# A change to a kernel

A Trainium2 kernel in Tile. Each change is traced through the code before it is run; then its result is given, and at the end why.

## The inputs

The reference program's inputs, by name, type and shape:

~~~text
L0_attn_u: float32 [8, 512, 256]
L0_attn_in_proj_w: float32 [1552, 256]
L0_attn_conv_w: float32 [1024, 1, 4]
L0_attn_conv_b: float32 [1024]
L0_attn_dt_bias: float32 [8]
L0_attn_A_log: float32 [8]
L0_attn_D: float32 [8]
L0_attn_fc_D_w: float32 [8, 512]
L0_attn_norm_w: float32 [512]
L0_attn_out_proj_w: float32 [256, 512]
L0_ffn_Wr: float32 [256, 8]
L0_ffn_br: float32 [8]
L0_ffn_W1: float32 [8, 256, 1024]
L0_ffn_b1: float32 [8, 1024]
L0_ffn_W2: float32 [8, 1024, 256]
L0_ffn_b2: float32 [8, 256]
L1_attn_Wq: float32 [256, 256]
L1_attn_Wk: float32 [256, 256]
L1_attn_Wv: float32 [256, 256]
L1_attn_Wo: float32 [256, 256]
L1_attn_W_down_kv: float32 [256, 64]
L1_attn_W_up_k: float32 [64, 256]
L1_attn_W_up_v: float32 [64, 256]
L1_ffn_router_w: float32 [8, 256]
L1_ffn_router_b: float32 [8]
L1_ffn_experts_inter: float32 [7, 256, 1024]
L1_ffn_experts_out: float32 [7, 1024, 256]
~~~

## The kernel

This version passes the check below. Parts that the changes do not touch are left out, as marked.

~~~python
import itertools
from contextlib import ExitStack
import concourse.bass as bass
import concourse.tile as tile
from concourse import mybir
from concourse._compat import with_exitstack
from concourse.masks import make_identity
FP = mybir.dt.float32
I32 = mybir.dt.int32
AF = mybir.ActivationFunctionType
ALU = mybir.AluOpType
AX = mybir.AxisListType
PSUM = bass.MemoryType.PSUM
DRAM = bass.MemoryType.DRAM
P = 128
B, S, DM = 8, 512, 256
NT = B * S
NTILE = NT // P
TPB = S // P
KC = DM // P
EPS = 1e-5
DI, NH, HD, DS = 512, 8, 64, 128
# ... lines 23 to 25 left out
NE, FF = 8, 1024
FC = FF // P
NBLK = (NT + NE * (P - 1)) // P
CAP = NT // NE
NE1 = NE - 1
NSLOT1 = NE1 * CAP
HALF = CAP // 2
DW = DM + 2 * NE
AH, AD, DL = 16, 16, 64
VW = AH * (AD + 1) + 16
# ... lines 36 to 43 left out
def tile_kernel(ctx: ExitStack, tc: tile.TileContext, t, out: bass.AP):
    nc = tc.nc
    V, A, G, T, Y = nc.vector, nc.scalar, nc.gpsimd, nc.tensor, nc.sync
    const = ctx.enter_context(tc.tile_pool(name="const", bufs=1))
    dram = ctx.enter_context(tc.tile_pool(name="dram", bufs=1, space=DRAM))
    def ctile(name, shape, dtype=FP, pool=None):
        return (pool or const).tile(shape, dtype, name=name, tag=name)
    def load(name, shape, pool=None):
        w = ctile("w_" + name, shape, pool=pool)
        Y.dma_start(out=w, in_=t[name])
        return w
    ident = ctile("ident", [P, P])
    make_identity(nc, ident)
    ones = ctile("ones", [P, P])
    G.memset(ones, 1.0)
    def triangle(name, op, cm, step):
        m = ctile(name, [P, P])
        G.affine_select(out=m, in_=ones, pattern=[[step, P]], compare_op=op, fill=0.0, base=0, channel_multiplier=cm)
# ... lines 62 to 66 left out
    pidx = ctile("pidx", [P, 1])
    G.iota(pidx, pattern=[[0, 1]], base=0, channel_multiplier=1, allow_small_or_imprecise_dtypes=True)
    iota_e = ctile("iota_e", [P, NE])
    G.iota(iota_e, pattern=[[1, NE]], base=-NE, channel_multiplier=0, allow_small_or_imprecise_dtypes=True)
    iota_t = ctile("iota_t", [P, NTILE])
    G.iota(iota_t, pattern=[[P, NTILE]], base=0, channel_multiplier=0, allow_small_or_imprecise_dtypes=True)
    zero = ctile("zero", [P, DW])
    G.memset(zero, 0.0)
    xd0 = dram.tile([NBLK * P, DM], FP, name="xd0", tag="xd0")
    yd0 = dram.tile([NBLK * P, DM], FP, name="yd0", tag="yd0")
    xd1 = dram.tile([NSLOT1, DW], FP, name="xd1", tag="xd1")
    x1 = dram.tile([NT + P, DM], FP, name="x1", tag="x1")
    xtd = dram.tile([B, P, KC, S], FP, name="xtd", tag="xtd")
    exd = dram.tile([4, P, P], FP, name="exd", tag="exd")
    EDGE = P // NH
    fdd = dram.tile([B, NH, S], FP, name="fdd", tag="fdd")
    xn1 = dram.tile([NT, DM], FP, name="xn1", tag="xn1")
    xtd1 = dram.tile([B, P, KC, S], FP, name="xtd1", tag="xtd1")
    def rows_of(src, b):
        return src[b * S : (b + 1) * S, :].rearrange("(c p) d -> p c d", p=P)
    def clear(dst, rows, lo, hi):
        n = rows // P
# ... lines 89 to 92 left out
    def norm_and_project(x_of, xn, xT_of, w_proj, n_proj, proj, pool, bank):
        for b in range(B):
# ... lines 95 to 107 left out
            xT = xT_of(b)
            for k in range(KC):
# ... lines 110 to 112 left out
                A.copy(xT[:, k, :], tp)
            pp = bank("pp", [P, TPB, n_proj], 1)
            for c in range(TPB):
                for k in range(KC):
                    T.matmul(
                        pp[:, c, :], xT[:, k, c * P : (c + 1) * P], w_proj[:, k, :],
# ... lines 119 to 159 left out
    def ranks(pool, bank, mask, hold):
        flat = mask.rearrange("p t e -> p (t e)")
        both = bank("both", [P, 2, NTILE * NE], 1)
        T.matmul(both[:, 0, :], row_lt, flat, start=True, stop=True)
        T.matmul(both[:, 1, :], ones, flat, start=True, stop=True)
# ... lines 165 to 169 left out
        while sh < NTILE:
# ... lines 171 to 174 left out
            sh *= 2
        rank = pool.tile(E3, FP, name="rk_r", tag="rk_r")
        V.tensor_tensor(rank, cum, total, ALU.subtract)
        V.tensor_tensor(rank, rank, pre, ALU.add)
        n = pool.tile([P, NE], FP, name="rk_n", tag="rk_n")
        V.tensor_copy(n, cum[:, NTILE - 1, :])
        return rank, n
    def slots_of(pool, oh, where, tag):
        pick = pool.tile(E3, FP, name="so_p", tag="so_p")
        V.tensor_tensor(pick, oh, where, ALU.mult)
# ... lines 185 to 195 stand in the diff
            for o in range(KC):
                ps = bank(n + "p", [P, S])
                if n == "q":
                    for k in range(KC):
                        T.matmul(
                            ps, w_q[:, k, o * P : (o + 1) * P], xT[:, k, :], start=(k == 0), stop=(k == KC - 1)
# ... lines 202 to 220 stand in the diff
    m2 = l0.enter_context(tc.tile_pool(name="m2", bufs=2))
    mp = l0.enter_context(tc.tile_pool(name="mp", bufs=1, space=PSUM))
    xs = ctx.enter_context(ExitStack())
    xn = xs.enter_context(tc.tile_pool(name="x0", bufs=1, side="right")).tile(
        [P, NTILE, DM], FP, name="xn0", tag="xn0"
    )
    r0 = ExitStack()
    r0p = r0.enter_context(tc.tile_pool(name="r0", bufs=2))
    r0b = r0.enter_context(tc.tile_pool(name="r0b", bufs=1))
    us = {}
    def ask(b):
        us[b] = m1.tile([P, TPB, DM], FP, name="u", tag="u", bufs=2)
        Y.dma_start(out=us[b], in_=rows_of(t["u"], b))
    ask(0)
    w_small = load("w_small", [P, KC, 2 * NH + NE], l0c)
    ask(1)
    dt_bias = load("dt_bias", [P, 2 * NH], l0c)
    a_log = load("a_log", [P, 2 * NH], l0c)
    br = load("br", [P, NE], l0c)
    conv_w = load("conv_w", [P, NXBC, 4], l0c)
    conv_b = load("conv_b", [P, NXBC], l0c)
    d_rep = load("d_rep", [P, HC], l0c)
    d_col = load("d_col", [NH, 1], l0c)
    fcd = load("fcd", [P, HC, 32], l0c)
    norm_w = load("norm_w", [P, HC], l0c)
    w_in = ctile("w_in", [P, KC, 2 * P * HC + NXBC * P - DI], pool=l0c)
    w_out = ctile("w_out", [P, HC, DM], pool=l0c)
    V.tensor_scalar(conv_w, conv_w, 0.5, None, ALU.mult)
    V.tensor_scalar(conv_b, conv_b, 0.5, None, ALU.mult)
    share = ctile("share", [P, 1], pool=l0c)
    G.memset(share, 1.0 / (32 * DI))
    LOW, MSK = (row_gt, row_lt), (row_le, row_ge)
    TRI = [l0c.tile([P, HP2], FP, name=f"half{d}", tag=f"half{d}") for d in range(2)]
    for d in range(2):
        for q in range(2):
            r = slice(q * HP2, (q + 1) * HP2)
            G.tensor_copy(TRI[d][r, :], MSK[d][r, r])
    pick = ctile("pick", [P, NH], pool=l0c)
# ... lines 259 to 265 left out
    gate = ctile("gate", [P, NTILE])
    slot0 = ctile("slot0", [P, NTILE], I32)
# ... lines 268 to 271 left out
    def bank(name, shape, tag="gen"):
        return mp.tile(shape, FP, name=name, tag=("e", "s")[tag] if isinstance(tag, int) else tag, bufs=2)
    def row(name):
        return m2.tile([P, S], FP, name=name, tag="row", bufs=8)
    proj = r0b.tile([P, NTILE, 2 * NH + NE], FP, name="proj0", tag="proj0")
    def steps():
        pool, big = r0p, r0b
        xTs = {}
        def keep(b):
            Y.dma_start(out=xtd[b], in_=xTs[b])
        def x_of(b):
# ... lines 283 to 286 left out
            n = NBLK // B + 1
            clear(xd0, NBLK * P, b * n, min(NBLK, (b + 1) * n))
            if b == 3:
                Y.dma_start(out=w_in, in_=t["w_in"])
            if b == 5:
                Y.dma_start(out=w_out, in_=t["w_out"])
            return us[b]
        def xT_of(b):
            xTs[b] = m2.tile([P, KC, S], FP, name="xT", tag="xT")
            return xTs[b]
        norm_and_project(x_of, xn, xT_of, w_small, 2 * NH + NE, proj, pool, bank)
        keep(B - 1)
# ... lines 299 to 301 left out
        A.activation(u, u, AF.Exp, scale=-1.0)
# ... lines 303 to 317 left out
        for d in range(2):
            of = slice(d * NH, (d + 1) * NH)
            V.tensor_tensor(da[:, d], dt[:, :, of], bc(ea[:, of], 1, [P, NTILE, NH]), ALU.mult)
    def route0():
        big = r0b
        _, pr = softmax_experts(big, proj[:, :, 2 * NH :], br)
# ... lines 324 to 349 left out
        G.iota(iota_b, pattern=[[1, NBLK]], base=0, channel_multiplier=0, allow_small_or_imprecise_dtypes=True)
# ... lines 351 to 358 left out
        for i in range(NTILE):
            one = G.indirect_dma_start(
# ... lines 361 to 363 left out
            for other in sent:
                tc.declare_no_dep(one.ins, other.ins, reason="rows go to slots of their own")
            sent.append(one)
            if i % 2:
                yield
    def decays():
# ... lines 370 to 377 left out
        for d in range(2):
            r = slice(d * HP2, (d + 1) * HP2)
# ... lines 380 to 384 left out
    def edges():
# ... lines 386 to 394 left out
        Y.dma_start(out=exd.rearrange("g p l -> p g l"), in_=e8)
    steps()
    l1c = tl = w_r = rb = w_q = w_o = w_uk = w_uv = w_kv = band = slot1 = iota_n = proj1 = vt0 = qk0 = r1b = noop = None
# ... lines 398 to 400 left out
    with ExitStack() as es:
        p1, p2, psum = m1, m2, mp
# ... lines 403 to 407 left out
        def fetch(j, *names):
            if j < NBLK:
                for name in names:
                    n, bufs = {"xd": (DM, 3), "w1": (KC * FF, 2), "w2": (FC * DM, 2), "b12": (FC + DM, 2)}[name]
                    w = held[name, j] = e2.tile([P, n], FP, name=name, tag=name, bufs=bufs)
                    if name == "xd":
                        Y.dma_start(out=w, in_=xd0[j * P : (j + 1) * P, :])
                    else:
                        G.indirect_dma_start(
# ... lines 417 to 420 left out
        def blocks():
            nonlocal e2
            r0.close()
            xs.close()
            e2 = es.enter_context(tc.tile_pool(name="e2", bufs=2, side="right"))
            def turned(j):
                xd = held.pop(("xd", j))
# ... lines 428 to 431 left out
                A.copy(xdT, tp)
# ... lines 433 to 439 left out
            for j in range(NBLK):
                xdT, (w1, w2, b12) = nxt, (held.pop((name, j)) for name in ("w1", "w2", "b12"))
                hT = [e2.tile([P, FC // 2, P], FP, name="hT", tag="hT", bufs=2) for _ in range(2)]
                for half in range(2):
                    hp = bank("h_ps", [P, FC // 2, P], "e")
                    for i in range(FC // 2):
                        f = half * FC // 2 + i
# ... lines 447 to 451 left out
                    for i in range(FC // 2):
                        f = half * FC // 2 + i
# ... lines 454 to 464 left out
                for f in range(FC):
                    T.matmul(
                        yp, hT[f // 4][:, f % 4, :], w2[:, f * DM : (f + 1) * DM], start=(f == 0), stop=(f == FC - 1)
# ... lines 468 to 472 left out
                V.tensor_tensor(yo, yp, b12[:, FC:], ALU.add)
                Y.dma_start(out=yd0[j * P : (j + 1) * P, :], in_=yo)
# ... lines 475 to 477 left out
        def late():
            asked = {}
            def ask(b, c):
                if c == 0:
                    x = tl.tile([P, TPB, DM], FP, name="xr", tag="xr", bufs=2)
                    Y.dma_start(out=x, in_=rows_of(x1, b))
                    asked[b] = (x, [])
                yg = tl.tile([P, DM], FP, name="yg", tag="yg", bufs=8)
                asked[b][1].append(yg)
                G.indirect_dma_start(
# ... lines 488 to 491 left out
            yield from second_weights()
            shape = [P, TPB]
            for b in range(B):
                while batch_done <= b:
                    yield
                if b not in asked:
                    for c in range(TPB):
                        ask(b, c)
                        if b < B - 1 or c == TPB - 1:
                            yield
                x, yg = asked[b]
                def ahead(c):
                    if (b + 1 in asked) if c else (b + 1 < B and batch_done > b + 1):
                        ask(b + 1, c)
                mv = tl.tile([P, TPB, 2], FP, name="mv1", tag="mv1", bufs=2)
                for c in range(TPB):
                    i = b * TPB + c
                    V.scalar_tensor_tensor(x[:, c, :], yg[c], gate[:, i : i + 1], x[:, c, :], ALU.mult, ALU.add)
                    st = tl.tile([P, 6], FP, name="st1", tag="st1", bufs=4)
                    V.bn_stats(st, x[:, c, :])
                    V.bn_aggr(mv[:, c, :], st)
                    if c == 1:
                        ahead(0)
                        yield
                ve = tl.tile(shape, FP, name="ve1", tag="ve1")
                V.tensor_scalar(ve, mv[:, :, 1], EPS, None, ALU.add)
                ahead(1)
                yield
                Y.dma_start(out=rows_of(x1, b), in_=x)
                sq = root(tl, ve, shape)
                ahead(2)
                yield
                rs = newton(tl, ve, sq, shape)
                xn = tl.tile([P, TPB, DM], FP, name="xn", tag="xn")
                for c in range(TPB):
                    V.tensor_scalar(xn[:, c, :], x[:, c, :], mv[:, c, 0:1], rs[:, c : c + 1], ALU.subtract, ALU.mult)
                ahead(3)
                yield
                Y.dma_start(out=rows_of(xn1, b), in_=xn)
                xT = tl.tile([P, KC, S], FP, name="xT1", tag="xT1")
                for k in range(KC):
                    tp = late_bank("tp1", [P, S])
                    for c in range(TPB):
                        T.transpose(tp[:, c * P : (c + 1) * P], xn[:, c, k * P : (k + 1) * P], ident)
                    A.copy(xT[:, k, :], tp)
                    yield
                Y.dma_start(out=xtd1[b], in_=xT)
                pp = late_bank("pp1", [P, TPB, NE])
                for c in range(TPB):
                    for k in range(KC):
                        T.matmul(
                            pp[:, c, :], xT[:, k, c * P : (c + 1) * P], w_r[:, k, :],
                            start=(k == 0), stop=(k == KC - 1),
                        )
# ... lines 546 to 553 stand in the diff
                    )
        def second_weights():
            nonlocal l1c, tl, w_r, rb, w_q, w_o, w_uk, w_uv, w_kv, band, slot1, iota_n, proj1, vt0, qk0
            es.close()
            l1c = ctx.enter_context(tc.tile_pool(name="l1c", bufs=1, side="right"))
            tl = tls.enter_context(tc.tile_pool(name="tl", bufs=1, side="right"))
            w_r = load("w_r", [P, KC, NE], l1c)
# ... lines 561 to 577 stand in the diff
                band, pattern=[[1, NBAND]], base=P - S, channel_multiplier=-1, allow_small_or_imprecise_dtypes=True
            )
            w_kv = ctile("w_kv", [P, KC, DL], pool=l1c)
            both = tl.tile([P, 2, KC, DM], FP, name="w_kt", tag="xr", bufs=2)
            Y.dma_start(out=both[:, 0], in_=t["w_kt"])
            Y.dma_start(out=both[:, 1], in_=t["w_vt"])
            w_dn = ctile("w_dn", [P, KC, DL], pool=tl)
            Y.dma_start(out=w_dn, in_=t["w_dn"])
            yield
            A.activation(band, band, AF.Abs)
            A.activation(band, band, AF.Exp, scale=-DECAY)
            V.tensor_tensor(both[:, 0], both[:, 0], both[:, 1], ALU.add)
            yield
            wp = bank("wp", [P, KC, DL], "e")
# ... lines 592 to 597 left out
            V.tensor_copy(w_kv, wp)
            yield
        def chain(parts):
            def piece():
                part, *args = parts.pop(0)
# ... lines 603 to 605 left out
        class Batch:
            def __init__(self, b):
                self.b = b
            def load(self):
                self.xT = p2.tile([P, KC, S], FP, name="xT", tag="xT")
                Y.dma_start(out=self.xT, in_=xtd[self.b])
            def project(self, o):
                pj = bank("pj", [P, S])
                for k in range(KC):
                    T.matmul(
                        pj, w_in[:, k, o * P : (o + 1) * P], self.xT[:, k, :], start=(k == 0), stop=(k == KC - 1)
                    )
                return pj
            def conv(self, q, out_):
                pj = self.project(HC + q)
# ... lines 621 to 631 left out
            def x_part(self, q):
                if q == 0:
                    self.x = p1.tile([P, HC, S], FP, name="x", tag="x")
                return self.conv(q, self.x[:, q, :])
            def bc_part(self, q):
                if q == 0:
                    self.bc = p2.tile([P, NXBC - HC, S], FP, name="bc", tag="bc")
                return self.conv(HC + q, self.bc[:, q, :])
            def skip(self):
# ... lines 641 to 644 left out
                A.copy(four, fp)
                def rest():
# ... lines 647 to 650 left out
                    Y.dma_start(out=fdd[self.b], in_=fd[:NH, :])
                return rest
            def ask(self, k):
                if k == 0:
                    self.fr = {}
                self.fr[k] = p2.tile([P, S], FP, name="fr", tag="fr")
                for i in range(2):
                    Y.dma_start(
                        out=self.fr[k][HD * i : HD * (i + 1), :], in_=bc(fdd[self.b, 2 * k + i, :], 0, [HD, S])
                    )
            def start(self):
                self.yT = p2.tile([P, HC, S], FP, name="yT", tag="yT")
# ... lines 663 to 666 left out
                def second(k):
                    y, x = self.yT[:, k, :], self.x[:, k, :]
                    for to, of in ((slice(1, S), slice(0, S - 1)), (slice(0, S - 1), slice(1, S))):
                        V.scalar_tensor_tensor(y[:, to], x[:, of], d_rep[:, k : k + 1], y[:, to], ALU.mult, ALU.add)
                return chain([(p, k) for k in range(HC) for p in (first, second)])
            def tokens(self, c):
                if c == 0:
                    self.xdt, self.b_tok = {}, {}
                i, cols = self.b * TPB + c, slice(c * P, (c + 1) * P)
# ... lines 676 to 679 left out
                A.copy(xt, xp)
                for d in range(2):
                    xdt = self.xdt[c, d] = p2.tile([P, DI], FP, name="xdt", tag="xdt", bufs=8)
                    G.tensor_tensor(heads(xdt), heads(xt), bc(dt[:, i, d * NH : (d + 1) * NH], 2, HP), ALU.mult)
                def b_part():
# ... lines 685 to 688 left out
                    bt = self.b_tok[c] = p2.tile([P, 2, P], FP, name="b_tok", tag="b_tok", bufs=5)
                    A.copy(bt[:, need[0] : need[-1] + 1, :], bp[:, need[0] : need[-1] + 1, :])
                return b_part
            def z_part(self, o):
                if o == 0:
                    self.z = p1.tile([P, HC, S], FP, name="z", tag="z")
                pj = self.project(o)
# ... lines 696 to 698 left out
            def gate(self):
                self.u = p1.tile([P, TPB, DM], FP, name="u", tag="u", bufs=2)
                Y.dma_start(out=self.u, in_=rows_of(t["u"], self.b))
# ... lines 702 to 706 left out
            def squares(self):
                ps = bank("ss", [P, S])
                for k in range(HC):
                    T.matmul(ps[32 * k : 32 * k + 32, :], ones[:, :32], self.z[:, k, :], start=True, stop=True)
                self.ss = row("ssr")
                A.copy(self.ss, ps)
            def scale(self):
                ps = bank("sm", [P, TPB])
                for c in range(TPB):
                    T.matmul(ps[:, c : c + 1], self.ss[:, c * P : (c + 1) * P], share, start=True, stop=True)
                shape = [P, TPB]
                ms = p2.tile(shape, FP, name="ms", tag="ms")
                def mean():
                    V.tensor_scalar(ms, ps, EPS, None, ALU.add)
                    return square_root
                def square_root():
                    sq = root(p2, ms, shape)
                    def rest():
                        self.rs = newton(p2, ms, sq, shape)
                    return rest
                return mean
            def output(self, c):
# ... lines 729 to 733 left out
                def add():
                    x = self.u[:, c, :]
                    V.scalar_tensor_tensor(x, op, self.rs[:, c : c + 1], x, ALU.mult, ALU.add)
                    if c == TPB - 1:
                        Y.dma_start(out=rows_of(x1, self.b), in_=self.u)
                return add
        class Chunk:
            def __init__(self, n):
# ... lines 742 to 744 left out
                self.cols = slice(self.c * P, (self.c + 1) * P)
                self.first, self.last = self.step == 0, self.step == TPB - 1
            def prepare(self):
                d = self.d
                self.au = p1.tile(HH, FP, name="au", tag="au")
                G.tensor_tensor(self.au, bc(da[:, d, self.i, :], 2, HH), bc(TRI[d], 1, HH), ALU.mult)
                if not self.first:
                    self.ex = p2.tile([P, HC, P], FP, name="ex", tag="ex", bufs=3)
                    at = self.i % EDGE * NH
                    for i in range(2):
                        Y.dma_start(
# ... lines 756 to 758 left out
            def segments(self):
                seg = psum.tile([P, 2, NH, HP2], FP, name="seg", tag="seg", bufs=1)
                for q in range(2):
                    r = slice(q * HP2, (q + 1) * HP2)
# ... lines 763 to 766 left out
                self.mt = p2.tile(H3, FP, name="mt", tag="mt")
# ... lines 768 to 831 left out
        N = len(chunk)
        pending = []
        def slot(work=None):
# ... lines 835 to 862 left out
        with tc.manual_schedule(engines=ENGINES):
            def others(n):
                b, j = n // 8, n % 8
                now, past, next_ = batch[b], batch.get(b - 1), batch.get(b + 1)
                work = []
# ... lines 868 to 881 left out
                elif j == 5:
                    put(next_, "bc_part", 1), put(now, "z_part", 0), put(now, "z_part", 1)
                elif j == 6:
                    put(next_, "bc_part", 2), put(next_, "bc_part", 3), put(now, "z_part", 2)
                else:
                    if b + 2 < B:
                        batch[b + 2].load()
                    put(next_, "tokens", 0), put(next_, "tokens", 3), put(now, "z_part", 3)
                return work
            rows, rest = itertools.chain(route0(), blocks()), late()
            def fill(n):
                for _ in range(n):
                    if next(rows, "end") == "end":
                        next(rest, None)
            for n in range(N):
                batch_done = n // 8 - (n % 8 < 5)
                work = others(n)
                now = chunk[n]
# ... lines 900 to 902 left out
                ahead = chunk[n + 1] if n + 1 < N else None
                def turn():
                    slot(work.pop(0) if work else None)
                if ahead:
                    ahead.segments()
# ... lines 908 to 910 left out
                if n % 8 == 5 and next_:
                    pending.append(beginning)
                fill(1)
                if ahead:
                    ahead.cross(range(NH // 2))
                now.inside()
                if ahead:
                    ahead.cross(range(NH // 2, NH))
                turn()
                fill(1)
                now.before()
                if ahead:
                    ahead.pairs(batch[ahead.b])
                fill(1)
                turn()
                now.behind()
                if ahead:
                    ahead.weigh()
                fill(1)
                while work:
# ... lines 931 to 937 left out
                if n % 8 == 3 and n // 8 < NE1:
# ... lines 939 to 942 left out
            last = batch[B - 1]
            pending.append(last.gate())
            while pending:
# ... lines 946 to 955 left out
            batch_done = B
# ... lines 957 to 960 left out
    with tc.tile_pool(name="a1", bufs=1) as p1, tc.tile_pool(name="a2", bufs=2) as p2, tc.tile_pool(
        name="ap", bufs=1, space=PSUM
    ) as psum, ExitStack() as es:
        def bank(name, shape):
            return psum.tile(shape, FP, name=name, tag="bank", bufs=1)
        late_bank = bank
        r1s = ExitStack()
        def route1():
            nonlocal r1b, noop
            tls.close()
            big = r1b = r1s.enter_context(tc.tile_pool(name="r1b", bufs=1, side="right"))
# ... lines 972 to 991 left out
            rank, _ = ranks(
# ... lines 993 to 995 left out
            V.tensor_tensor(noop, pr[:, :, NE1], mask[:, :, NE1], ALU.mult)
# ... lines 997 to 999 left out
            G.memset(valid[:, :, NE1 : NE1 + 1], 0.0)
# ... lines 1001 to 1009 left out
        def expert_rows(e, half):
            at = slice(e * CAP + half * HALF, e * CAP + (half + 1) * HALF)
            xd = e2.tile([P, 2, DW], FP, name="e_xd", tag="e_rows")
            Y.dma_start(out=xd, in_=xd1[at, :].rearrange("(c p) d -> p c d", p=P))
            return xd
        def expert_w1(e):
            w1 = e1.tile([P, KC, FF], FP, name="e_w1", tag="e_w1")
            Y.dma_start(out=w1, in_=t["ei"][e])
            return w1
        def experts():
            w1, xd = expert_w1(0), expert_rows(0, 0)
            yield
            for e in range(NE1):
                w2 = e1.tile([P, FC, DM], FP, name="e_w2", tag="e_w2")
                Y.dma_start(out=w2, in_=t["eo"][e])
                for half in range(2):
# ... lines 1026 to 1030 left out
                    A.copy(xdT, tp)
# ... lines 1032 to 1037 left out
                    to = e2.tile([P, 2], I32, name="e_to", tag="e_to")
                    V.tensor_copy(to, none)
                    yield
                    hT = e1.tile([P, FC, HALF], FP, name="e_hT", tag="e_hT")
                    for f in range(FC):
# ... lines 1043 to 1051 left out
                    elif e + 1 < NE1:
                        w1, xd = expert_w1(e + 1), expert_rows(e + 1, 0)
                    yo = e2.tile([P, 2, DM], FP, name="e_yo", tag="e_yo")
                    for c in range(2):
                        yp = bank("e_yp", [P, DM])
                        for f in range(FC):
                            T.matmul(
                                yp, hT[:, f, c * P : (c + 1) * P], w2[:, f, :], start=(f == 0), stop=(f == FC - 1)
                            )
                            if f % 2 == 1 and f < FC - 1:
                                yield True
                        A.mul(yo[:, c, :], yp, share[:, c : c + 1])
                        G.indirect_dma_start(
                            out=x1, out_offset=bass.IndirectOffsetOnAxis(ap=to[:, c : c + 1], axis=0),
                            in_=yo[:, c, :], in_offset=None, bounds_check=NT + P - 1, oob_is_err=True,
                            compute_op=ALU.add,
                        )
                        yield
        def spread(rows, got, n, by=None):
            for g in range(4):
# ... lines 1072 to 1095 stand in the diff
                b, c = i // TPB, i % TPB
                if c == 0 and b + 2 < B:
                    ask_rows(b + 2)
                if c == 0:
                    V.tensor_copy(to_send[b][:, :, DM : DM + NE], to_send["shares"][:, i : i + TPB, :])
                    V.tensor_copy(to_send[b][:, :, DM + NE :], bc(iota_n[:, i : i + TPB], 2, [P, TPB, NE]))
                x = to_send[b][:, c, :]
                at = turn(r1b, i)
                for k in range(2):
                    one = G.indirect_dma_start(
                        out=xd1, out_offset=bass.IndirectOffsetOnAxis(ap=at[:, k : k + 1], axis=0),
                        in_=x, in_offset=None, bounds_check=NSLOT1 - 1, oob_is_err=False,
                    )
                    for other in sent:
                        tc.declare_no_dep(one.ins, other.ins, reason="rows go to slots of their own")
                    sent.append(one)
# ... lines 1112 to 1114 left out
        def ask_rows(b):
            to_send[b] = r1b.tile([P, TPB, DW], FP, name="xs", tag="xs", bufs=B)
            Y.dma_start(out=to_send[b][:, :, :DM], in_=rows_of(xn1, b))
        def turn(pool, i):
            at = pool.tile([P, 2], I32, name="at", tag="at", bufs=6)
            V.tensor_copy(at, slot1[:, i, :])
            return at
        class Ending:
            def __init__(self, b, c, op, held):
                self.i, self.c, self.op, (self.oT, self.os) = b * TPB + c, c, op, held
                self.at = slice(c * P, (c + 1) * P)
            def out(self):
                self.last = p2.tile([P, P], FP, name="osq", tag="osq")
                A.copy(self.last, self.op[:, self.at])
            def divide(self):
# ... lines 1130 to 1133 left out
                sm = p2.tile([P, 8], FP, name="smq", tag="smq")
                V.reciprocal(sm, tq[:, :, AD])
                self.oq = p2.tile([P, 8, AD], FP, name="oq", tag="oq")
                V.tensor_tensor(self.oq, tq[:, :, :AD], bc(sm, 2, [P, 8, AD]), ALU.mult)
            def back(self):
                tp = psum.tile([P, P], FP, name="tb", tag="s_ps", bufs=4)
                T.transpose(tp, self.oq.rearrange("p h d -> p (h d)"), ident)
                A.copy(self.oT[:, 1, self.at], tp)
            def project(self):
                fp = psum.tile([P, DM], FP, name="finq", tag="s_ps", bufs=4)
                for j in range(KC):
                    T.matmul(fp, self.oT[:, j, self.at], w_o[:, j, :], start=(j == 0), stop=(j == KC - 1))
                V.tensor_tensor(x_sb[:, self.i, :], x_sb[:, self.i, :], fp, ALU.add)
                Y.dma_start(out=out[self.i * P : (self.i + 1) * P, :], in_=x_sb[:, self.i, :])
        def finish(b, oT):
            for c in range(TPB):
# ... lines 1150 to 1152 left out
                fo = p2.tile([P, DM], FP, name="fo", tag="fo")
                A.copy(fo, fp)
# ... lines 1155 to 1160 left out
        def send(b):
            G.dma_start(out=rows_of(out, b), in_=x_sb[:, b * TPB : (b + 1) * TPB, :])
        def combine():
            for b in range(B):
                G.dma_start(out=x_sb[:, b * TPB : (b + 1) * TPB, :], in_=rows_of(x1, b), accum_op=ALU.add)
# ... lines 1166 to 1169 left out
        class Step:
            def __init__(self, b, g, c, inputs):
                self.b, self.g, self.c = b, g, c
                self.q, self.k, self.v = inputs["q"][g], inputs["k"][g], inputs["v"]
            def scores(self):
                cols = slice(self.c * P, (self.c + 1) * P)
                at = S - P - self.c * P
                sp = [psum.tile([P, S], FP, name="s_ps", tag="s_ps", bufs=4) for _ in range(4)]
                for i in range(4):
                    r = slice(32 * i, 32 * i + AD)
                    T.matmul(sp[i], self.q[r, cols], self.k[r, :], start=True, stop=True)
                self.p = [p2.tile([P, S], FP, name="s1", tag="s1", bufs=12) for _ in range(4)]
                mx = p2.tile([P, 4], FP, name="mx", tag="mx", bufs=4)
                self.ng = p2.tile([P, 4], FP, name="ng", tag="ng", bufs=4)
                for i in range(4):
                    V.tensor_scalar(self.p[i], sp[i], -CLAMP, CLAMP, ALU.max, ALU.min)
                for i in range(4):
                    V.tensor_tensor_reduce(
                        out=self.p[i], in0=self.p[i], in1=band[:, at : at + S], scale=1.0,
                        scalar=-3.0e38, op0=ALU.mult, op1=ALU.max, accum_out=mx[:, i : i + 1],
                    )
                V.tensor_scalar(self.ng, mx, -1.0, None, ALU.mult)
            def exps(self, heads):
                for i in heads:
                    A.activation(self.p[i], self.p[i], AF.Exp, bias=self.ng[:, i : i + 1])
            def transpose(self, pT, heads):
                cc = self.c % 2
                for i in heads:
                    pp = psum.tile([P, TPB, P], FP, name="p_ps", tag="p_ps", bufs=2)
                    for k in range(TPB):
                        T.transpose(pp[:, k, :], self.p[i][:, k * P : (k + 1) * P], ident)
                    A.copy(pT[i][:, :, cc * P : (cc + 1) * P], pp)
            def values(self, pT, op):
                half = self.c // 2
                for k in range(TPB):
                    for i in range(4):
                        h = 4 * self.g + i
                        T.matmul(
                            op[32 * i : 32 * i + 32, half * 2 * P : (half + 1) * 2 * P],
                            self.v[:, k, h * (AD + 1) : h * (AD + 1) + 32], pT[i][:, k, :],
                            start=(k == 0), stop=(k == TPB - 1),
                        )
        def divide(b, g, op, od, rd, held):
            os = p1.tile([P, S], FP, name="os", tag="row", bufs=2)
            A.copy(os, op)
            if b == B - 1 and g == 2:
                held.append(os)
                return
            Y.dma_start(out=od[g].rearrange("i r s -> (i r) s"), in_=os)
# ... lines 1219 to 1222 left out
            if j == 0:
                held.append(p1.tile([P, KC, S], FP, name="oT", tag="oT"))
            oT = held[0]
            sm = p2.tile([P, 32], FP, name="sm", tag="sm")
            for gg in range(2):
                Y.dma_start(out=oT[64 * gg : 64 * gg + 64, j, :], in_=od[2 * j + gg, :, :AD, :])
                Y.dma_start(
                    out=sm[64 * gg : 64 * gg + 64, :],
                    in_=od[2 * j + gg, :, AD, :].rearrange("i (p f) -> i p f", f=32),
                )
            yield
            V.reciprocal(sm, sm)
            Y.dma_start(out=rd[8 * j : 8 * j + 8, :].rearrange("h (p f) -> (h p) f", f=32), in_=sm)
            rb = p1.tile([P, S], FP, name="rb", tag="row", bufs=2)
            Y.dma_start(out=rb, in_=bc(rd[8 * j : 8 * j + 8, :], 1, [8, AD, S]))
            yield
            yield
            V.tensor_tensor(oT[:, j, :], oT[:, j, :], rb, ALU.mult)
# ... lines 1241 to 1257 stand in the diff
                for _ in range(k):
# ... lines 1259 to 1266 stand in the diff
                            half_done.clear()
                        return True
                    except StopIteration:
# ... lines 1270 to 1276 stand in the diff
                if late_left:
                    last_rows(LATE[n])
                    return
                if next(routing, "end") != "end":
                    return
                for _ in range(2):
                    if next(sends, "end") == "end" and ready is None:
                        ready = n
                        r1s.close()
                        e1 = es.enter_context(tc.tile_pool(name="f1", bufs=1, side="right"))
                        e2 = es.enter_context(tc.tile_pool(name="f2", bufs=2, side="right"))
                        work = experts()
                        next(work)
            steps = [(b, g, c) for b in range(B) for g in range(4) for c in range(TPB)]
            N = len(steps)
# ... lines 1292 to 1316 stand in the diff
                for chain in list(chains):
                    if next(chain, "end") == "end":
                        chains.remove(chain)
                if ready is not None and n == ready + 3:
                    idle.append(work)
                begun = n >= 1
                if begun:
                    fill()
                if 1 <= n <= N:
                    done[n - 1].exps((0, 1))
                m = n - 2
                if m >= 0 and m % 2 == 0 and m >= 2:
# ... lines 1329 to 1334 left out
                    elif s.c == TPB - 1:
                        chains.append(divide(s.b, s.g, s_op, *s.scratch))
                        next(chains[-1], None)
                    if begun:
                        fill()
                if 0 <= m < N:
                    if m % 2 == 0:
                        s_pT = [p2.tile([P, TPB, 2 * P], FP, name="pT", tag="pT", bufs=5) for _ in range(4)]
# ... lines 1343 to 1362 left out
            for _ in rows:
# ... lines 1364 to 1366 left out
            for one in tails[:2]:
                one.project()
            for part in ("divide", "back", "project"):
                for one in tails[2:]:
                    getattr(one, part)()
            while fill() or chains:
                for chain in list(chains):
                    if next(chain, "end") == "end":
                        chains.remove(chain)
            for _ in rows:
                pass
def layout(i):
    import numpy as np
    def rows(w):
        return w.reshape(-1, P, w.shape[-1]).transpose(1, 0, 2)
    def cols(v):
        return v.reshape(-1, P).T
# ... lines 1384 to 1387 left out
    a = {
        "u": i["L0_attn_u"].reshape(NT, DM),
        "w_in": rows(w_in[:, :n_in]),
        "w_small": rows(np.concatenate([w_in[:, n_in:], i["L0_ffn_Wr"]], axis=1)),
        "w_out": rows(i["L0_attn_out_proj_w"].T),
        "norm_w": cols(i["L0_attn_norm_w"]),
        "conv_w": rows(i["L0_attn_conv_w"].reshape(-1, 4)),
        "conv_b": cols(i["L0_attn_conv_b"]),
        "d_rep": cols(np.repeat(i["L0_attn_D"], HD)),
        "d_col": i["L0_attn_D"].reshape(NH, 1),
        "fcd": rows(np.pad(i["L0_attn_fc_D_w"].T, ((0, 0), (0, 32 - NH)))),
# ... lines 1399 to 1401 left out
        "w1": i["L0_ffn_W1"].reshape(NE, KC, P, FF).transpose(0, 2, 1, 3).reshape(NE * P, KC * FF),
        "w2": i["L0_ffn_W2"].reshape(NE, FC, P, DM).transpose(0, 2, 1, 3).reshape(NE * P, FC * DM),
        "b12": np.concatenate([
            i["L0_ffn_b1"].reshape(NE, FC, P).transpose(0, 2, 1).reshape(NE * P, FC), np.repeat(i["L0_ffn_b2"], P, 0),
        ], axis=1),
        "w_r": rows(i["L1_ffn_router_w"].T),
        "rb": every(i["L1_ffn_router_b"]),
        "w_q": rows(i["L1_attn_Wq"]),
        "w_kt": rows(i["L1_attn_Wk"].T),
        "w_vt": rows(i["L1_attn_Wv"].T),
# ... lines 1412 to 1418 stand in the diff
    return {k: np.ascontiguousarray(v) for k, v in a.items()}
def build(arrays):
    import concourse.bacc as bacc
    nc = bacc.Bacc("TRN2", target_bir_lowering=False, num_devices=1)
    t = {
        k: nc.dram_tensor(f"in_{k}_dram", v.shape, mybir.dt.from_np(v.dtype), kind="ExternalInput").ap()
        for k, v in arrays.items()
    }
    out = nc.dram_tensor("out_0_dram", (NT, DM), FP, kind="ExternalOutput").ap()
    with tile.TileContext(nc) as tc:
        tile_kernel(tc, t, out)
    return nc
def kernel(**inputs):
    import numpy as np
    from concourse.bass_utils import run_bass_kernel_spmd
    arrays = layout({k: np.asarray(v) for k, v in inputs.items()})
    nc = build(arrays)
    r = run_bass_kernel_spmd(nc, [{f"in_{k}_dram": v for k, v in arrays.items()}], core_ids=[0])
    return r.results[0]["out_0_dram"].reshape(B, S, DM)
~~~

## The check

Each version is built for the chip and then run in the instruction-level simulator with its race detector on. The run must end, and the outputs must be finite and agree with the reference within bounds. A version can fail by a data race, a semaphore race, a deadlock, NaN or inf, wrong values, a read of memory that it has not written, or a refusal by the build. The simulator fills memory that was never written with NaN and refuses most reads of bytes that still belong to an earlier tile. Tile gives a tile its slot at its first write; tiles of one tag take their slots in the order in which the code first writes them, while other ready work may be reordered; a deadlock over slots is found when the kernel is built.

## Change 1, to the kernel above

~~~diff
--- before.py
+++ after.py
@@ -185,11 +185,16 @@
         s = pool.tile([P, NTILE], FP, name="so_s" + tag, tag="so_s" + tag)
         V.tensor_reduce(s, pick, AX.X, ALU.add)
         return s
-    def project(xT, lat, flat, vt, rows, bank, spread=None):
-        lp = bank("lp", [DL, S])
+    HS = S // 2
+    SIDES = [(i, slice(i * DL, (i + 1) * DL)) for i in range(2)]
+    def project(xT, lat, flat, vt, rows, bank):
+        lp = bank("lp", [P, HS])
         for k in range(KC):
-            T.matmul(lp, w_kv[:, k, :], xT[:, k, :], start=(k == 0), stop=(k == KC - 1))
-        A.copy(lat[:DL, :], lp)
+            for i, r in SIDES:
+                T.matmul(
+                    lp[r, :], w_kv[:, k, :], xT[:, k, i * HS : (i + 1) * HS], start=(k == 0), stop=(k == KC - 1)
+                )
+        A.copy(lat, lp)
         yield
         for n in ("q", "k"):
             fl = flat(n)
@@ -202,19 +207,29 @@
                         )
                     A.mul(fl[:, o, :], ps, 1.0 / 16.0)
                 else:
-                    T.matmul(ps, w_uk[:, o * P : (o + 1) * P], lat[:DL, :], start=True, stop=True)
+                    for i, r in SIDES:
+                        T.matmul(
+                            ps[:, i * HS : (i + 1) * HS], w_uk[r, o * P : (o + 1) * P], lat[r, :],
+                            start=True, stop=True,
+                        )
                     A.copy(fl[:, o, :], ps)
                 yield
             Y.dma_start(out=rows[n].rearrange("(o p) s -> p o s", p=P), in_=fl)
-            if spread:
-                spread(n)
-        for c in range(TPB):
-            vp = bank("vp", [P, VW])
-            T.matmul(vp, lat[:, c * P : (c + 1) * P], w_uv, start=True, stop=True)
-            A.copy(vt[:, c, :], vp)
-            yield
+        for c in range(2):
+            vp = bank("vp", [P, 2, AH * AD])
+            for i, r in SIDES:
+                T.matmul(vp[:, i, :], lat[r, c * P : (c + 1) * P], w_uv[r, :], start=True, stop=True)
+            A.copy(
+                vt[:, c::2, : AH * (AD + 1)].rearrange("p t (h e) -> p t h e", e=AD + 1)[:, :, :, :AD],
+                vp.rearrange("p t (h e) -> p t h e", e=AD),
+            )
+            yield
+    def with_ones(vt):
+        G.memset(vt[:, :, : AH * (AD + 1)].rearrange("p t (h e) -> p t h e", e=AD + 1)[:, :, :, AD:], 1.0)
+        G.memset(vt[:, :, AH * (AD + 1) :], 0.0)
+        return vt
     def rows_qk():
-        return {n: dram.tile([DM, S], FP, name=n + "d", tag=n + "d", bufs=2) for n in ("q", "k")}
+        return {n: dram.tile([DM, S], FP, name=n + "d", tag=n + "d", bufs=B) for n in ("q", "k")}
     l0 = ctx.enter_context(ExitStack())
     l0c = l0.enter_context(tc.tile_pool(name="l0c", bufs=1))
     m1 = l0.enter_context(tc.tile_pool(name="m1", bufs=1))
@@ -546,8 +561,7 @@
                 yield
                 V.tensor_copy(proj1[:, b * TPB : (b + 1) * TPB, :], pp)
                 if b == 0:
-                    lat = tl.tile([DL + 1, S], FP, name="lat", tag="lat")
-                    G.memset(lat[DL : DL + 1, :], 1.0)
+                    lat = tl.tile([P, HS], FP, name="lat", tag="lat")
                     yield from project(
                         xT, lat, lambda n: tl.tile([P, KC, S], FP, name=n + "c", tag="xn"), vt0, qk0,
                         lambda name, shape: bank(name, shape, "e"),
@@ -561,17 +575,16 @@
             rb = load("rb", [P, NE], l1c)
             w_q = load("w_q", [P, KC, DM], l1c)
             w_o = load("w_o", [P, KC, DM], l1c)
-            w_uk = load("w_uk", [DL, DM], l1c)
-            w_uv = ctile("w_uv", [DL + 1, VW], pool=l1c)
-            G.memset(w_uv, 0.0)
-            hv = w_uv[:, : AH * (AD + 1)].rearrange("p (h e) -> p h e", e=AD + 1)
-            Y.dma_start(out=hv[:DL, :, :AD], in_=t["w_uv"])
-            G.memset(hv[DL : DL + 1, :, AD : AD + 1], 1.0)
+            w_uk = ctile("w_uk", [P, DM], pool=l1c)
+            w_uv = ctile("w_uv", [P, AH * AD], pool=l1c)
+            for _, r in SIDES:
+                Y.dma_start(out=w_uk[r, :], in_=t["w_uk"])
+                Y.dma_start(out=w_uv[r, :], in_=t["w_uv"])
             slot1 = ctile("slot1", [P, NTILE, 2], I32, l1c)
             iota_n = ctile("iota_n", [P, NTILE], pool=l1c)
             G.iota(iota_n, pattern=[[P, NTILE]], base=-NT, channel_multiplier=1, allow_small_or_imprecise_dtypes=True)
             proj1 = ctile("proj1", [P, NTILE, NE], pool=l1c)
-            vt0 = ctile("vt0", [P, TPB, VW], pool=l1c)
+            vt0 = with_ones(ctile("vt0", [P, TPB, VW], pool=l1c))
             qk0 = rows_qk()
             band = ctile("band", [P, NBAND], pool=l1c)
             G.iota(
@@ -1072,24 +1085,45 @@
                 wide = p2.tile([P, S], FP, name=n + "T", tag=n + "T", bufs=6)
                 for i in range(4):
                     h = 4 * g + i
-                    to, of = wide[32 * i : 32 * i + AD, :], rows[n][h * AD : (h + 1) * AD, :]
+                    to, of = wide[32 * i : 32 * i + AD, :], rows[h * AD : (h + 1) * AD, :]
                     if by:
                         by.dma_start(out=to, in_=of)
                     else:
                         loads.append((to, of))
-                got[n].append(wide)
+                got.append(wide)
         loads = []
         def load_some(k):
             for to, of in loads[:k]:
                 Y.dma_start(out=to, in_=of)
             del loads[:k]
-        def inputs_of(b, xT, got):
-            rows = rows_qk()
-            got["v"] = p2.tile([P, TPB, VW], FP, name="vt", tag="vt")
-            yield from project(
-                xT, lat, lambda n: p1.tile([P, KC, S], FP, name=n + "c", tag="qkc"), got["v"], rows, bank,
-                lambda n: spread(rows, got, n),
-            )
+        kept = {}
+        def inputs():
+            xT = {}
+            def ask_xT(b):
+                if b < B:
+                    xT[b] = p2.tile([P, KC, S], FP, name="xT", tag="xT")
+                    Y.dma_start(out=xT[b], in_=xtd1[b])
+            ask_xT(1)
+            for b in range(1, B):
+                if b + 1 < B - 1:
+                    ask_xT(b + 1)
+                elif b == B - 1:
+                    ask_xT(b)
+                    yield
+                rows = rows_qk()
+                yield from project(
+                    xT.pop(b), lat, lambda n: p1.tile([P, KC, S], FP, name=n + "c", tag="qkc"), vt1, rows, bank
+                )
+                vd = dram.tile([P, TPB, VW], FP, name="vd", tag="vd", bufs=B)
+                Y.dma_start(out=vd, in_=vt1)
+                kept[b] = (rows, vd)
+        def inputs_of(b):
+            rows, vd = kept.pop(b)
+            got = {"q": [], "k": [], "v": p2.tile([P, TPB, VW], FP, name="vt", tag="vt")}
+            Y.dma_start(out=got["v"], in_=vd)
+            for n in ("q", "k"):
+                spread(rows[n], got[n], n)
+            return got
         def send_rows():
             sent = []
             for i in range(NTILE):
@@ -1241,17 +1275,23 @@
             yield
             if g == 3:
                 urgent.insert(0, finish(b, oT))
-        lat = p1.tile([DL + 1, S], FP, name="lat", tag="lat")
-        G.memset(lat[DL : DL + 1, :], 1.0)
+        lat = p1.tile([P, HS], FP, name="lat", tag="lat")
+        vt1 = with_ones(p1.tile([P, TPB, VW], FP, name="vt1", tag="vt1"))
         with tc.manual_schedule(engines=ENGINES):
             got = {"q": [], "k": [], "v": vt0}
-            spread(qk0, got, "q", Y)
-            spread(qk0, got, "k", A)
+            spread(qk0["q"], got["q"], "q", Y)
+            spread(qk0["k"], got["k"], "k", A)
             finished, combined = set(), set()
-            urgent, idle, chains = [], [], []
+            urgent, ahead, idle, chains = [], [inputs()], [], []
+            WORK = NE1 * 2 * (1 + FC + 2 * FC // 2)
+            LAST = 118
+            spent = 0
+            def due():
+                return WORK * (n - ready - 2) / (LAST - ready - 2)
             rows, routing, sends, work, ready, e1 = combine(), route1(), send_rows(), None, None, None
             LATE = (2, 2, 2, 2, 2)
             half_done = []
+            early = 0
             late_left = True
             def last_rows(k):
                 nonlocal late_left
@@ -1259,8 +1299,11 @@
                     if next(rest, "end") == "end":
                         late_left = False
             def fill():
-                while queue := half_done or urgent or idle:
+                nonlocal spent, early
+                while queue := half_done or urgent or (early and ahead) or (idle if idle and spent < due() else []):
                     try:
+                        early -= queue is ahead
+                        spent += queue[0] is work
                         if next(queue[0]):
                             half_done[:] = queue[:1]
                         else:
@@ -1270,7 +1313,7 @@
                         queue.pop(0)
                 return False
             def more():
-                if ready is not None and n > ready + 3:
+                if spent == WORK:
                     next(rows, None)
             def follow():
                 nonlocal work, ready, e1, e2
@@ -1292,25 +1335,22 @@
             last_rows(1)
             done = []
             tails = []
-            inputs = {0: got}
             for n in range(N + 3):
                 if n < N:
                     b, g, c = steps[n]
-                    if (g, c) == (0, 3) and b + 1 < B:
-                        xT = p2.tile([P, KC, S], FP, name="xT", tag="xT")
-                        Y.dma_start(out=xT, in_=xtd1[b + 1])
-                    if (g, c) == (1, 2) and b + 1 < B:
-                        inputs[b + 1] = {"q": [], "k": []}
-                        urgent.append(inputs_of(b + 1, xT, inputs[b + 1]))
+                    if (g, c) == (2, 0) and b + 1 < B:
+                        got = inputs_of(b + 1)
                     if (g, c) == (0, 0):
+                        now_in = got
                         od = dram.tile([4, 4, 32, S], FP, name="od", tag="od", bufs=2)
                         rd = dram.tile([AH, S], FP, name="rd", tag="rd", bufs=2)
                         scratch = (od, rd, [])
-                    now = Step(b, g, c, inputs[b])
+                    now = Step(b, g, c, now_in)
                     now.scratch = scratch
                     done.append(now)
                     now.scores()
                 load_some(6)
+                early = 2
                 if n == N + 1:
                     for one in tails:
                         one.back()
@@ -1412,7 +1452,7 @@
         "w_o": rows(i["L1_attn_Wo"]),
         "w_dn": rows(i["L1_attn_W_down_kv"]),
         "w_uk": i["L1_attn_W_up_k"],
-        "w_uv": i["L1_attn_W_up_v"].reshape(DL, AH, AD),
+        "w_uv": i["L1_attn_W_up_v"].reshape(DL, AH * AD),
         "ei": i["L1_ffn_experts_inter"].reshape(NE1, KC, P, FF).transpose(0, 2, 1, 3),
         "eo": i["L1_ffn_experts_out"].reshape(NE1, FC, P, DM).transpose(0, 2, 1, 3),
     }
~~~

### Trace

1. The diff, hunk by hunk.
- `project`, latent part: `lp` goes from `[DL, S]` to `[P, HS]` with `HS = 256`. Two accumulation groups sit on partitions 0-63 and 64-127 of one PSUM tile. `lat` becomes `[128, 256]`.
- `project`, k part: `ps` `[P, S]` is written by two matmuls, operands on partitions `r`, columns `i*HS:(i+1)*HS`.
- `project`, v part: `vp` is `[P, 2, 256]`, two matmuls with operands on `r`, and a strided `A.copy` into `vt`. `with_ones` is new. The DRAM tags `qd` and `kd` go to `bufs=B`.
- `late`: `lat` in `tl` is `[P, HS]`, and the ones row is gone.
- `second_weights`: `w_uk` and `w_uv` are `[128, 256]`, loaded twice, once per half. `vt0` passes through `with_ones`.
- `spread` takes `rows[n]` and `got[n]`. The new generator `inputs` projects batches 1 to 7 into `vt1` and the DRAM tag `vd`. `inputs_of` only loads.
- Setup: `lat`, `vt1`, the `ahead` queue, `WORK`, `LAST`, `spent`, `due`, `early`.
- `fill` and `more`: new queue order and counters.
- Main loop: `inputs_of(b + 1)` at `(g, c) == (2, 0)`, `now_in`, `early = 2`.
- `layout`: `w_uv` is `[64, 256]`.

2. The latent matmuls. `lp` holds 256 fp32, 1 KiB, in one bank. The order is k=0 i=0 (`start`, partitions 0-63), k=0 i=1 (`start`, 64-127), k=1 i=0, k=1 i=1. Does the second `start=True` clear the first group's bits? The Trainium skill, PSUM — Partial Sum Buffer, states that a first matmul clears the bank only on the quadrants it writes, and that groups in different quadrants are independent. i=0 writes quadrants 0-1 and i=1 writes quadrants 2-3. Both operands span 128 partitions, so these are column tiles, which the same page allows on one bank. `A.copy(lat, lp)` reads 128 × 256 elements, all written. `lat[r]` for side i holds tokens `i*256` to `i*256+255`.

3. The k matmuls.
`T.matmul(ps[:, i * HS : (i + 1) * HS], w_uk[r, o * P : (o + 1) * P], lat[r, :], start=True, stop=True)`
- o=0, i=0: operands on SBUF partitions 0-63, K=64, M=128, output columns 0-255, bytes 0-1023 of `ps`, partitions 0-127.
- o=0, i=1: operands on partitions 64-127, output columns 256-511, bytes 1024-2047, partitions 0-127.
- o=1 repeats this on the next `ps`.
The values are right: both groups are single matmuls, and the second `start` clears bits but leaves the data in columns 0-255. Both halves of `w_uk` are loaded by the loop over `SIDES`.

4. Which array tiles do those two matmuls use? The Trainium skill, TensorE: Matmul & The Clock Gate, states that the row position of a tile follows the start partition of `lhsT` and `rhs`, and that matmuls in distinct row groups run at the same time, starting a few ns apart. i=0 is row tile 0 and i=1 is row tile 64. `ps` is `[128, 512]` fp32, 2048 bytes per partition, exactly one bank. Both outputs cover all four quadrants of it. The PSUM page cited in step 2 states that different row tiles must not access one bank at once, that software has to keep them apart, and that such a pair raised the collision error at 4 or more columns. Here each writes 256 columns.

5. Does anything order the two? They are neighbours on TensorE, with nothing between them in the `for i, r in SIDES` loop. They write disjoint columns, and both only read `lat` and `w_uk`. Tile gives two TensorE instructions on one bank queue order only. Start and end in program order do not prevent overlap in time across row tiles. No wait and no `add_manual_dep` stands in the printed lines. By contrast, `Step.scores` gives each row slice `r = slice(32 * i, 32 * i + AD)` its own tile `sp[i]`, so each row tile there has its own bank. The pair in `ps` is a bank conflict, first met in `late` at `b == 0`, o=0 of `"k"`, through `bank(name, shape, "e")`.

6. The v matmuls. `vp` is `[128, 2, 256]` fp32, again 2048 bytes, one bank. c=0: i=0 takes `lat[0:64, 0:128]` (tokens 0-127, chunk 0), i=1 takes `lat[64:128, 0:128]` (tokens 256-383, chunk 2). c=1 gives chunks 1 and 3. `vt[:, c::2]` is chunks c and c+2, which matches. The operands again start at partitions 0 and 64 and write one bank on all quadrants, so the conflict of step 5 recurs here.

7. Bytes of `vt`. The copy writes columns `17h` to `17h+15`, and `with_ones` writes `17h+16` and columns 272-287. `values` reads up to `15*17 + 32 = 287`, inside `VW = 288`. `vd` copies all of `vt1`, fully written once both c trips and the memsets are done. The memsets are GpSimd writes to SBUF, legal. `vt1` is rewritten for batch b+1 after the DMA to `vd` reads it, a dependency on one tile that Tile tracks.

8. DRAM tags. `qd` and `kd` see `qk0` plus 7 batches, 8 tiles for `bufs=8`. `vd` sees 7 tiles.

9. Is `kept[b + 1]` there in time? `project` yields 1 + 4 + 2 = 7 times, and `kept[1]` is set on the 8th `next`. With `early = 2` per step and two `fill()` calls on even n but one printed on odd n, about 1.5 to 2 advances fall in each step. `inputs_of(1)` runs at n=8, after steps 1-7, roughly 10 or more advances, with `urgent` empty that early. Later batches gain further lead. Lines 1329-1334 and 1343-1362 are left out and may hold more calls.

10. `xtd1` reads. `ask_xT(1)` and `ask_xT(2)` run at n=1, and `ask_xT(7)` near advance 43, past n=20. `LATE` has five entries, so `late` ends within the first few steps. How many batches of `late` remain at loop entry depends on lines left out. The special case for `B - 1` points to only the last being open.

11. Counters. `WORK = 7 * 2 * (1 + 8 + 8) = 238`, where `2 * FC // 2 = 8`. Per half the y part yields 3 + 1 per c, 8 in all, which agrees. The yields of the `hT` loop are left out. In the closing `while fill() or chains`, n = 130, and `due()` is 238·(128−ready)/(116−ready), above 238, so `idle` still drains. `idle` is empty until `ready` is set, so `due()` never meets `None`. The `for _ in rows` right after the main loop runs out whatever is left of `combine`.

12. Space. `a1` gains `vt1`, 4·288·4 = 4608 bytes, and `lat` falls from 2048 to 1024 bytes. The total cannot be formed from the printed lines. The PSUM tiles of `project` stay at one bank each.

13. Weighing. Values, written bytes and slot counts hold on the printed lines. The timing of `kept` and `xtd1` rests partly on unseen lines and shows no fault. The fault that stands on every schedule is the pair of matmuls from row tiles 0 and 64 into the one bank of `ps`, then of `vp`, with queue order alone between them. It comes at batch 0 of `late`, ahead of all the new scheduling code. The forecast is a PSUM bank conflict reported as a data race.

Verdict before the run: it fails with a data race (chance of passing: 14 in 100).

### Result

The version failed with a data race.

~~~text
PsumBankConflict: PSUM bank conflict (core 0): PE WRITE(kp_7719) and the earlier PE WRITE(kp_7719) both use PSUM bank 1, partitions 0-31, and nothing orders them: the earlier instruction is PE instruction #2535 and engine PE is only synchronized with PE instructions through #2519. PSUM collision: two Tensor Engine matmuls from different row tiles (stationary operands at SBUF partitions 0 and 64, tiling mode 64x128) write the same PSUM bank quadrant (partitions 0-127 and 0-127) without ordering. The PE array runs different row tiles of one tiling mode concurrently; on trn2 this is NRT error 1004 (PSUM_COLLISION) at 4 or more fp32 columns per matmul and silently wrong sums at 1-2 columns.
Prior Instruction I-7720 :  PE Matmult wait:S[DMAHW0_49]>=592 out=[dt.float32@kp_7719_set:[[512, 128], [1, 256]]] in=[dt.float32@lat_7631_set:[[256, 64], [1, 256]], dt.float32@w_uk_7235_set:[[256, 64], [1, 128]]] start_tensor_calc=True stop_tensor_calc=True tile_size=(64, 128) tile_position=(0, 0)  update:S[PE_49]++1
Current Instruction I-7721 :  PE Matmult wait:S[DMAHW2_49]>=592 out=[dt.float32@kp_7719_set+256:[[512, 128], [1, 256]]] in=[dt.float32@lat_7631_set+16384:[[256, 64], [1, 256]], dt.float32@w_uk_7235_set+16384:[[256, 64], [1, 128]]] start_tensor_calc=True stop_tensor_calc=True tile_size=(64, 128) tile_position=(64, 0)  update:S[PE_49]++1
~~~

## Trying a fix

Steps 4 to 6 found it: I-7720 and I-7721 are the `i=0` and `i=1` matmuls on `w_uk[r]`, stationary partitions 0 and 64, both writing `kp_7719` in bank 1. The repair can separate banks or order the sides; `vp` needs the same cure.

~~~diff
--- before.py
+++ after.py
@@ -200,6 +200,6 @@
             fl = flat(n)
             for o in range(KC):
-                ps = bank(n + "p", [P, S])
                 if n == "q":
+                    ps = bank(n + "p", [P, S])
                     for k in range(KC):
                         T.matmul(
@@ -209,19 +209,17 @@
                 else:
                     for i, r in SIDES:
-                        T.matmul(
-                            ps[:, i * HS : (i + 1) * HS], w_uk[r, o * P : (o + 1) * P], lat[r, :],
-                            start=True, stop=True,
-                        )
-                    A.copy(fl[:, o, :], ps)
+                        ps = bank(n + "p", [P, HS])
+                        T.matmul(ps, w_uk[r, o * P : (o + 1) * P], lat[r, :], start=True, stop=True)
+                        A.copy(fl[:, o, i * HS : (i + 1) * HS], ps)
                 yield
             Y.dma_start(out=rows[n].rearrange("(o p) s -> p o s", p=P), in_=fl)
         for c in range(2):
-            vp = bank("vp", [P, 2, AH * AD])
             for i, r in SIDES:
-                T.matmul(vp[:, i, :], lat[r, c * P : (c + 1) * P], w_uv[r, :], start=True, stop=True)
-            A.copy(
-                vt[:, c::2, : AH * (AD + 1)].rearrange("p t (h e) -> p t h e", e=AD + 1)[:, :, :, :AD],
-                vp.rearrange("p t (h e) -> p t h e", e=AD),
-            )
+                vp = bank("vp", [P, AH * AD])
+                T.matmul(vp, lat[r, c * P : (c + 1) * P], w_uv[r, :], start=True, stop=True)
+                A.copy(
+                    vt[:, c + 2 * i, : AH * (AD + 1)].rearrange("p (h e) -> p h e", e=AD + 1)[:, :, :AD],
+                    vp.rearrange("p (h e) -> p h e", e=AD),
+                )
             yield
     def with_ones(vt):
~~~

With tag `e` the two sides get separate live tiles; with `bank` and `bufs=1` the second matmul waits for the first side's `A.copy`. Each copy precedes the next allocation, so no slot deadlock is expected. Chunks `c + 2 * i` and the yield count are unchanged, and PSUM does not grow. The risk is a second fault in the new scheduling, such as `spent == WORK` or the order of `combine`, resting partly on unseen lines. A pass is likelier than not. Chance of passing: 80 in 100.

The patched version passed the check.

The pass confirms the values in the simulator, and the space and the absence of a slot deadlock at the build; the patched version was not run on a chip. The patch cures the fault in both places. With tag `bank` and `bufs=1` it gives up back-to-back issue of the two sides, and `project` now evacuates k and v with four `A.copy` calls each instead of two. The `vp` hunk was not tested alone, so its need is not proven by a run.

## Why change 1 failed

The rule that decides the case is in the message and in the Trainium skill, PSUM — Partial Sum Buffer, which agree: different row tiles of one tiling mode must not write one bank quadrant unordered. That page records error 1004 at 4 or more columns, so a chip is harmed too. Before the change `lat[:DL, :]` and `w_uk` started at partition 0, and one matmul filled each `ps` of the k part and each `vp`, so no second row tile met the bank.

The trace in hindsight. The forecast was right. Steps 4 and 5 decided it. One count in step 9 is off: the second printed `fill()` stands under `m >= 2`, so even n has two calls only from n=4, and the printed calls give 9 advances over steps 1-7, not 10 or more, still enough for the 8 needed. The place "in `late` at `b == 0`" is likely; the message names no batch. The `vp` conflict of step 6 was not run to, and the patched version removes it. Steps 9, 10 and 11 rested on left-out lines, and step 12 formed no total. The build ended, which settles space and `kept`. The patched version keeps 7 yields in `project` and the scheduling code, which clears the `xtd1` and counter doubts in the simulator only.

To carry over. When a change stacks matmul operands on different start partitions (`lat[r, :]` at 0 and 64), check whether neighbouring matmuls from those row tiles write the same PSUM bank and quadrant. Disjoint columns do not separate them; row tiles of one tiling mode need a PSUM bank or quadrant of their own, or a wait or an explicit drain between them.
